# A change to a kernel

A Trainium2 kernel in Tile for eight cores. Each change is traced through the code before it is run; then its result is given, and at the end why.

## The inputs

From the reference program:

~~~python
kernel_name = 'mk_xattn_ffn_d1_seqx_r8_a23d23'
~~~

The reference program's inputs, by name, type and shape, before any split over the cores:

~~~text
x: bfloat16 [32, 64, 128]
ctx_1024: bfloat16 [32, 64, 128]
fside_BxSx3_0: bfloat16 [32, 64, 3]
L0_xattn_Wq: bfloat16 [128, 128]
L0_xattn_bq: bfloat16 [128]
L0_xattn_Wk: bfloat16 [128, 128]
L0_xattn_bk: bfloat16 [128]
L0_xattn_Wv: bfloat16 [128, 128]
L0_xattn_bv: bfloat16 [128]
L0_xattn_Wo: bfloat16 [128, 128]
L0_xattn_bo: bfloat16 [128]
L0_xattn_dist_emb: bfloat16 [33, 16]
L0_ffn_gate_wi: bfloat16 [128, 512]
L0_ffn_gate_bi: bfloat16 [512]
L0_ffn_gate_wo: bfloat16 [512, 128]
L0_ffn_gate_bo: bfloat16 [128]
L0_ffn_exp_wi: bfloat16 [8, 128, 512]
L0_ffn_exp_bi: bfloat16 [8, 512]
L0_ffn_exp_wo: bfloat16 [8, 512, 128]
L0_ffn_exp_bo: bfloat16 [8, 128]
~~~

## The kernel

This version passes the check below.

~~~python
import math
import ml_dtypes
import numpy as np
from concourse import bass, mybir
BF = mybir.dt.bfloat16
F16 = mybir.dt.float16
F32 = mybir.dt.float32
I32 = mybir.dt.int32
ACTF = mybir.ActivationFunctionType
ALU = mybir.AluOpType
AX = mybir.AxisListType
ET = mybir.EngineType
SELU_L = 1.0507009873554805
SELU_A = 1.6732632423543772
NB = 4
L = 64
D = 128
H = 16
HD = 8
E = 8
F = 512
FC = 4
NTOK = NB * L
C = 32
ISQ = 1.0 / math.sqrt(HD)
def input_shard_spec():
    ax = ("core_a", "core_b", "hbm")
    return {
        "x": (ax, None, None),
        "ctx_1024": (ax, None, None),
        "fside_BxSx3_0": (ax, None, None),
    }
def _consts():
    p = np.arange(128)
    thr = ((p % 32) + 1.0) ** 2 * (25.0 / 1024.0)
    h8 = (p[:, None] // HD) % 8 == np.arange(8)[None, :]
    mks = p[:, None] // 32 == np.arange(4)[None, :]
    iota = np.broadcast_to(np.arange(1, C + 1) - 64.0, (128, C))
    return np.concatenate(
        [thr[:, None], -(thr * (1 - 2.0 ** -21))[:, None], mks, h8, iota], axis=1
    ).astype(np.float32)
def bc(ap, axis, n):
    v = ap.unsqueeze(axis)
    shape = list(v.shape)
    shape[axis] = n
    return v.to_broadcast(shape)
def kernel(tc, ins, outs):
    nc = tc.nc
    out = outs[0]
    x, ctx, fs = ins["x"], ins["ctx_1024"], ins["fside_BxSx3_0"]
    de = ins["L0_xattn_dist_emb"]
    colf_d = nc.inline_tensor(_consts(), name="c_colf")
    DVE, ACT, PE, POOL = nc.vector, nc.scalar, nc.tensor, nc.gpsimd
    with (
        tc.sbuf_pool(name="c", bufs=1) as cp,
        tc.sbuf_pool(name="w", bufs=3) as wp,
        tc.psum_pool(name="ps", bufs=4) as pp,
        tc.manual_schedule(),
    ):
        def ct_(shape, dt, name):
            return cp.tile(shape, dt, name=name)
        def bank(name, pool=pp, tag="s"):
            return pool.tile([128, 512], F32, name=name, tag=tag)
        pq = ct_([128, 2, L, 3], BF, "pq")
        pk = ct_([128, 2, 3], BF, "pk")
        xt = ct_([128, 2, D], BF, "xt")
        xp = ct_([128, 2, D], BF, "xp")
        ct = ct_([128, 2, D], BF, "ct")
        colf = ct_([128, 14 + C], F32, "colf")
        Wq, Wk, Wv, Wo = [ct_([D, D], BF, n) for n in ("Wq", "Wk", "Wv", "Wo")]
        emb = ct_([128, 2 * H], BF, "emb")
        bz = ct_([128, 9, D], BF, "bz")
        brow = bz[:, 0:4, :]
        gbo, gbi, ebi, ebo, e0 = [bz[:, 4 + i, :] for i in range(5)]
        gwi = ct_([D, F], BF, "gwi")
        gwo = ct_([D, FC, D], BF, "gwo")
        ewi = ct_([D, E, F], BF, "ewi")
        ewo = ct_([D, E, FC, D], BF, "ewo")
        z = ct_([128, 512], BF, "z")
        DVE.memset(z[:], 0.0)
        DVE.memset(bz[:].rearrange("p a b -> p (a b)"), 0.0)
        DVE.memset(e0[0:1], 1.0)
        e0c = bc(e0, 1, 2)
        def pairv(ap):
            return ap[:, :, :].rearrange("b s d -> (b s) d").rearrange("(a p) d -> p a d", p=128)
        fsf = fs[:, :, :].rearrange("b k c -> (b k c)")
        sld, gld = nc.sync.dma_start, nc.gpsimd.dma_start
        n3 = L * 3
        fsb = fsf.rearrange("(a b f) -> b a f", b=2, f=n3)
        pqv = [pq[64 * hb:64 * hb + 64].rearrange("p a k c -> p a (k c)") for hb in range(2)]
        sld(out=pk[:], in_=fsf.rearrange("(a p c) -> p a c", p=128, c=3))
        sld(out=pqv[0], in_=bc(fsb[0], 0, 64))
        sld(out=xt[:], in_=pairv(x))
        sld(out=ct[:], in_=pairv(ctx))
        sld(out=Wk[:], in_=ins["L0_xattn_Wk"][:, :])
        sld(out=Wv[:], in_=ins["L0_xattn_Wv"][:, :])
        sld(out=colf[:], in_=colf_d[:, :])
        sld(out=Wq[:], in_=ins["L0_xattn_Wq"][:, :])
        sld(out=brow[0:1, 2, :], in_=ins["L0_xattn_bv"][:].unsqueeze(0))
        sld(out=brow[0:1, 0, :], in_=ins["L0_xattn_bq"][:].unsqueeze(0))
        sld(out=Wo[:], in_=ins["L0_xattn_Wo"][:, :])
        sld(out=gwi[:], in_=ins["L0_ffn_gate_wi"][:, :])
        sld(out=gwo[:], in_=ins["L0_ffn_gate_wo"][:, :].rearrange("(c p) h -> p c h", c=FC))
        sld(out=brow[0:1, 3, :], in_=ins["L0_xattn_bo"][:].unsqueeze(0))
        sld(out=gbi[0:FC], in_=ins["L0_ffn_gate_bi"][:].rearrange("(c p) -> c p", c=FC))
        sld(out=gbo[0:1], in_=ins["L0_ffn_gate_bo"][:].unsqueeze(0))
        sld(out=ebi[0:E * FC], in_=ins["L0_ffn_exp_bi"][:, :].rearrange("e (c p) -> (e c) p", c=FC))
        sld(out=ebo[0:E], in_=ins["L0_ffn_exp_bo"][:, :])
        sld(out=xp[:].rearrange("p a d -> p (a d)"), in_=x[:, :, :].rearrange("b s d -> (b s d)").rearrange("(p f) -> p f", p=128))
        for g in range(2):
            e2 = slice(4 * g, 4 * g + 4)
            sld(out=ewi[:, e2, :], in_=ins["L0_ffn_exp_wi"][e2, :, :].rearrange("e h f -> h e f"))
            sld(out=ewo[:, e2], in_=ins["L0_ffn_exp_wo"][e2, :, :].rearrange("e (c p) h -> p e c h", c=FC))
        lna = ct_([128, 1], F32, "lna")
        DVE.memset(lna[:], math.log(SELU_A))
        dummy = ct_([1, 1], F32, "dummy")
        ACT.activation(out=dummy[:], in_=lna[0:1, :], func=ACTF.Exp)
        mhalf = ct_([128, 2], F32, "mhalf")
        DVE.memset(mhalf[:], -0.5)
        vm = ct_([128, NB, 8, 18], F16, "vm")
        QB = ct_([128, 2, 2, 128], F16, "QB")
        DVE.memset(vm[:].rearrange("p a b c -> p (a b c)"), 0.0)
        DVE.memset(QB[:].rearrange("p a b c -> p (a b c)"), 0.0)
        for c in range(2):
            DVE.memset(vm[64 * c:64 * c + 64, :, :, 16 + c], 1.0)
        def heat(tile, n, w=512):
            for _ in range(n):
                PE.matmul(tile[:, 0:w], lhsT=z[:, 0:128], rhs=z[:, 0:w], start=True, stop=True, skip_group_check=True)
        one = ct_([128, 128], BF, "one")
        gld(out=pqv[1], in_=bc(fsb[1], 0, 64))
        POOL.memset(one[:], 1.0)
        id2 = ct_([128, 64], F16, "id2")
        POOL.affine_select(out=id2[:], in_=one[:, 0:64], pattern=[[-1, 64]], compare_op=ALU.is_equal, fill=0.0, base=0, channel_multiplier=1)
        POOL.affine_select(out=id2[:], in_=id2[:], pattern=[[-1, 64]], compare_op=ALU.not_equal, fill=1.0, base=-64, channel_multiplier=1)
        sel_w = ct_([128, L, 32], F16, "sel_w")
        ACT.copy(out=sel_w[:, 32:64], in_=bc(id2[:, 32:64], 2, 32))
        DVE.tensor_copy(out=sel_w[:, 0:32], in_=bc(id2[:, 0:32], 2, 32))
        ident = ct_([128, 128], BF, "ident")
        POOL.affine_select(out=ident[:], in_=one[:], pattern=[[-1, 128]], compare_op=ALU.is_equal, fill=0.0, base=0, channel_multiplier=1)
        gld(out=brow[0:1, 1, :], in_=ins["L0_xattn_bk"][:].unsqueeze(0))
        gld(out=emb[:], in_=bass.AP(de[:, :].tensor, 0, [[0, 4], [H, 32], [1, 2 * H]]))
        id16 = ct_([128, 128], F16, "id16")
        POOL.tensor_copy(out=id16[:], in_=ident[:])
        def mm(o, lhsT, rhs, start=False, stop=True):
            PE.matmul(o, lhsT=lhsT, rhs=rhs, start=start, stop=stop, skip_group_check=True)
        warm = bank("warm")
        heat(warm, 8)
        dif = ct_([128, 2, 3, L], F32, "dif")
        DVE.tensor_tensor(out=dif[:].rearrange("p a c k -> p a k c"), in0=pq[:], in1=bc(pk[:], 2, L), op=ALU.subtract)
        sq = ct_([128, 2, 3, L], F32, "sq")
        ACT.activation(out=sq[:], in_=dif[:], func=ACTF.Square)
        mv1 = ct_([128, 2, 2], F32, "mv1")
        rs1 = ct_([128, 2], F32, "rs1")
        st = [wp.tile([128, 6], F32, name="st") for _ in range(2)]
        for i in range(2):
            DVE.bn_stats(out=st[i][:], in_=xt[:, i, :])
        for i in range(2):
            DVE.bn_aggr(out=mv1[:, i, :], in_=st[i][:])
        s2 = ct_([128, 2, L], F32, "s2")
        DVE.tensor_tensor(out=s2[:], in0=sq[:, :, 0, :], in1=sq[:, :, 1, :], op=ALU.add)
        ve1 = ct_([128, 2], F32, "ve1")
        DVE.tensor_scalar(out=ve1[:], in0=mv1[:, :, 1], scalar1=1e-5, scalar2=None, op0=ALU.add)
        POOL.tensor_tensor(out=rs1[:], in0=ve1[:], in1=mhalf[:], op=ALU.pow)
        DVE.tensor_tensor(out=s2[:], in0=s2[:], in1=sq[:, :, 2, :], op=ALU.add)
        tp = pp.tile([128, 2, 128], BF, name="tp", tag="s")
        for i in range(2):
            PE.transpose(tp[:, i, :], ct[:, i, :], ident[:])
        ctT = ct_([128, NTOK], BF, "ctT")
        ACT.copy(out=ctT[:], in_=tp[:].rearrange("p a b -> p (a b)"))
        psk = bank("psk")
        mm(psk[:, 0:256], brow[:, 1, :], e0c, start=True)
        mm(psk[:, 0:256], Wk[:], ctT[:])
        kTs = ct_([128, 2, 2, L], F16, "kTs")
        psv = pp.tile([128, NB, D], F32, name="psv", tag="s")
        for b in range(NB):
            for c in range(2):
                mm(psv[64 * c:64 * c + 64, b, :], ctT[:, L * b:L * b + L], Wv[:], start=(b == 0))
        mm(psv[:], e0, bc(brow[:, 2, :], 1, NB))
        hl = ct_([128, 2, 2, L], F16, "hl")
        hs = ct_([128, 2, L], F16, "hs")
        DVE.tensor_scalar(out=hs[64:128], in0=s2[64:128], scalar1=30.0, scalar2=None, op0=ALU.min)
        DVE.tensor_scalar(out=hl[0:64, :, 0, :], in0=s2[0:64], scalar1=30.0, scalar2=None, op0=ALU.min)
        ACT.copy(out=hl[0:64, :, 1, :], in_=hs[64:128])
        for hh in range(2):
            for hb in range(2):
                ACT.copy(out=kTs[64 * hb:64 * hb + 64, hh], in_=psk[64 * hh:64 * hh + 64, 0:256].rearrange("p (a b k) -> p b a k", a=2, b=2)[:, hb])
        DVE.scalar_tensor_tensor(out=hl[64:128, :, 1, :], in0=s2[64:128], scalar=30.0, in1=hs[64:128], op0=ALU.min, op1=ALU.subtract)
        DVE.scalar_tensor_tensor(out=hl[64:128, :, 0, :], in0=s2[0:64], scalar=30.0, in1=hl[0:64, :, 0, :], op0=ALU.min, op1=ALU.subtract)
        KM = ct_([128, 8, 2, 2, L], F16, "KM")
        def kmask(eng, h):
            eng.tensor_scalar(out=KM[:, h].rearrange("p a b k -> p (a b k)"), in0=kTs[:].rearrange("p a b k -> p (a b k)"), scalar1=colf[:, 6 + h:7 + h], scalar2=None, op0=ALU.mult)
        embd = ct_([128, H], F32, "embd")
        POOL.tensor_tensor(out=embd[:], in0=emb[:, H:2 * H], in1=emb[:, 0:H], op=ALU.subtract)
        ebD = ct_([128, 4, H], F16, "ebD")
        POOL.tensor_tensor(out=ebD[:], in0=bc(embd[:], 1, 4), in1=bc(colf[:, 2:6], 2, H), op=ALU.mult)
        ebA = ct_([128, 4, H], F16, "ebA")
        POOL.tensor_scalar(out=ebA[:], in0=ebD[:], scalar1=0.5, scalar2=None, op0=ALU.mult)
        xn = ct_([128, 2, D], F16, "xn")
        for i in range(2):
            DVE.tensor_scalar(out=xn[:, i, :], in0=xt[:, i, :], scalar1=mv1[:, i, 0:1], scalar2=rs1[:, i:i + 1], op0=ALU.subtract, op1=ALU.mult)
        sel_tiles = {}
        def sel(st):
            pr, jq = st // 4, st % 4
            ps = pp.tile([128, 4, 128], F32, name="selp", tag="s")
            for jj in range(4):
                j = 4 * jq + jj
                mm(ps[:, jj, :], sel_w[:, 4 * j:4 * j + 4, :].rearrange("p a b -> p (a b)"), hl[:, pr, :, :].rearrange("p a b -> p (a b)"), start=True)
            sel_tiles[st] = ps
        oh_tiles = {}
        def step(st, act):
            oh = wp.tile([128, 4, 128], BF, name="oh", bufs=5)
            ps = sel_tiles[st]
            if act:
                ACT.activation(out=oh[:], in_=ps[:], func=ACTF.Sign, bias=colf[:, 1:2])
                oh_tiles[st] = (oh, ebA)
            else:
                DVE.tensor_scalar(out=oh[:], in0=ps[:], scalar1=colf[:, 0:1], scalar2=-0.5, op0=ALU.is_ge, op1=ALU.add)
                oh_tiles[st] = (oh, ebD)
        oT = ct_([128, 2, 128], F16, "oT")
        P = [wp.tile([128, H, L], F16, name="P") for _ in range(2)]
        pT = [wp.tile([128, 8, 128], F16, name="pT") for _ in range(2)]
        with tc.psum_pool(name="pb", bufs=2) as pb:
            S = [pb.tile([128, L, H], F32, name="S", tag="S") for _ in range(2)]
            def bias(st):
                pr, jq = st // 4, st % 4
                oh, eb = oh_tiles[st]
                for jj in range(4):
                    j = 4 * jq + jj
                    mm(S[pr][:, 4 * j:4 * j + 4, :].rearrange("p k h -> p (k h)"), oh[:, jj, :], eb[:].rearrange("p a h -> p (a h)"), start=(j % 8 == 0), stop=False)
            def scores(pr):
                for kh in range(2):
                    for hh in range(2):
                        mm(S[pr][:, 32 * kh:32 * kh + 32, 8 * hh:8 * hh + 8], QB[:, hh, pr, :],
                           KM[:, :, hh, pr, 32 * kh:32 * kh + 32].rearrange("p h k -> p k h"), stop=False)
            nm = {}
            def rowmax(pr):
                t = wp.tile([128, H], BF, name="nm", bufs=2)
                DVE.tensor_reduce(out=t[:], in_=S[pr][:].rearrange("p k h -> p h k"), axis=AX.X, op=ALU.max, negate=True)
                nm[pr] = t
            def submax(pr):
                for kh in range(2):
                    mm(S[pr][:, 32 * kh:32 * kh + 32, :].rearrange("p k h -> p (k h)"), ident[:], bc(nm[pr][:], 1, 32))
            def expo(pr, q):
                hs_ = slice(8 * q, 8 * q + 8)
                ACT.activation(out=P[pr][:, hs_, :], in_=S[pr][:, :, hs_].rearrange("p k h -> p h k"), func=ACTF.Exp)
            def ptrans(pr, q, n):
                b = bank("pt")
                heat(b, n)
                pt = b[:].bitcast(F16)[:, 0:512].rearrange("p (a b) -> p a b", b=128)
                for hp in range(4):
                    h0 = 8 * q + 2 * hp
                    PE.transpose(pt[:, hp, :], P[pr][:, h0:h0 + 2, :].rearrange("p a b -> p (a b)"), id16[:])
                return pt
            def pevac(pr, q, pt, eng):
                eng(out=pT[pr][:, 4 * q:4 * q + 4, :], in_=pt)
            def pvmm(pr, q, po):
                v = po[:, 0:144].rearrange("p (a c) -> p a c", c=18)
                for hp in range(4 * q, 4 * q + 4):
                    for hb in range(2):
                        mm(v[64 * hb:64 * hb + 64, hp, :], pT[pr][:, hp, 64 * hb:64 * hb + 64], vm[:, 2 * pr + hb, hp, :], start=(hp == 0))
            sel(0)
            step(0, True)
            tp = pp.tile([128, 2, 128], F16, name="tp", tag="s")
            for i in range(2):
                PE.transpose(tp[:, i, :], xn[:, i, :], id16[:])
            xnT = ct_([128, NTOK], F16, "xnT")
            ACT.copy(out=xnT[:], in_=tp[:].rearrange("p a b -> p (a b)"))
            sel(1)
            step(1, False)
            for c in range(2):
                ACT.copy(
                    out=vm[64 * c:64 * c + 64, :, :, 8 * c:8 * c + 8],
                    in_=psv[64 * c:64 * c + 64].rearrange("p b (hp two d) -> p b hp two d", two=2, d=8)[:, :, :, c, :])
            for h in range(3):
                kmask(POOL, h)
            for h in range(3, 6):
                kmask(DVE, h)
            sel(2)
            step(2, True)
            psq = [bank("psq") for _ in range(2)]
            for t in psq:
                mm(t[:, 0:256], Wq[:], xnT[:], start=True)
                mm(t[:, 0:256], brow[:, 0, :], e0c)
            for hb in range(2):
                for hh in range(2):
                    src = psq[hb][64 * hh:64 * hh + 64, 0:256].rearrange("p (a b k) -> p b a k", a=2, b=2)[:, hb]
                    dst = QB[64 * hb:64 * hb + 64, hh, :, 64 * hb:64 * hb + 64]
                    if hb == 0:
                        ACT.activation(out=dst, in_=src, func=ACTF.Copy, scale=ISQ)
                    else:
                        DVE.tensor_scalar(out=dst, in0=src, scalar1=ISQ, scalar2=None, op0=ALU.mult)
            for h in range(6, 8):
                kmask(DVE, h)
            bias(0)
            bias(1)
            sel(3)
            step(3, False)
            sel(4)
            step(4, True)
            bias(2)
            sel(5)
            step(5, False)
            sel(6)
            step(6, True)
            scores(0)
            bias(3)
            sel(7)
            step(7, True)
            rowmax(0)
            bias(4)
            bias(5)
            bias(6)
            scores(1)
            bias(7)
            submax(0)
            rowmax(1)
            expo(0, 0)
            expo(0, 1)
            b0 = bank("pt")
            heat(b0, 1)
            submax(1)
            pt0 = ptrans(0, 0, 0)
            pevac(0, 0, pt0, DVE.tensor_copy)
            expo(1, 0)
            expo(1, 1)
            pt1 = ptrans(0, 1, 0)
            pevac(0, 1, pt1, DVE.tensor_copy)
            pt2 = ptrans(1, 0, 0)
            po0 = bank("po")
            pvmm(0, 0, po0)
            pvmm(0, 1, po0)
            pevac(1, 0, pt2, DVE.tensor_copy)
            pt3 = ptrans(1, 1, 0)
        def attn_rc(v):
            rc = wp.tile([128, 8, 2], F32, name="rc")
            DVE.reciprocal(out=rc[:], in_=v[:, :, 16:18])
            return rc
        def attn_on(v, rc):
            on = wp.tile([128, H, HD], F16, name="on")
            DVE.tensor_tensor(out=on[:].rearrange("p (a c) d -> p a c d", c=2), in0=v[:, :, 0:16].rearrange("p a (c d) -> p a c d", c=2), in1=bc(rc[:], 3, HD), op=ALU.mult)
            return on
        def attn_out(pr, on):
            pst = pp.tile([128, 128], F16, name="pst", tag="s")
            PE.transpose(pst[:], on[:].rearrange("p a b -> p (a b)"), id16[:])
            ACT.copy(out=oT[:, pr, :], in_=pst[:])
        def oproj_pre(pr, n, pool):
            pw = bank("pw", pool, "w")
            heat(pw, n)
            mm(pw[:, 0:128], e0, brow[:, 3, :], start=True)
            mm(pw[:, 0:128], ident[:], xt[:, pr, :])
            return pw
        mv2 = ct_([128, 2, 2], F32, "mv2")
        rs2 = ct_([128, 2], F32, "rs2")
        xc = ct_([128, 2, D], F16, "xc")
        yn = ct_([128, 2, D], F16, "yn")
        ynT = ct_([128, 2, 128], F16, "ynT")
        bos = ct_([128, D], BF, "bos")
        bos8 = ct_([128, D], BF, "bos8")
        wvg = gwi[:].rearrange("p (c f) -> p f c", c=FC)
        def ln2_bn(pr, pw):
            st_ = wp.tile([128, 6], F32, name="st")
            DVE.bn_stats(out=st_[:], in_=pw[:, 0:128])
            return st_
        def ln2_rs(pr, st_):
            DVE.bn_aggr(out=mv2[:, pr, :], in_=st_[:])
            ve = wp.tile([128, 1], F32, name="ve")
            DVE.tensor_scalar(out=ve[:], in0=mv2[:, pr, 1:2], scalar1=1e-5, scalar2=None, op0=ALU.add)
            POOL.tensor_tensor(out=rs2[:, pr:pr + 1], in0=ve[:], in1=mhalf[:, 0:1], op=ALU.pow)
        def ln2_center(pr, pw):
            DVE.tensor_scalar(out=xc[:, pr, :], in0=pw[:, 0:128], scalar1=mv2[:, pr, 0:1], scalar2=None, op0=ALU.subtract)
        def ln2_diag(pr):
            dg = wp.tile([128, 128], F16, name="dg")
            DVE.tensor_scalar(out=dg[:], in0=id16[:], scalar1=rs2[:, pr:pr + 1], scalar2=None, op0=ALU.mult)
            return dg
        def ln2_T(pr, dg, n):
            pst = bank("pyn")
            heat(pst, n)
            mm(pst[:, 0:128], xc[:, pr, :], dg[:], start=True)
            ACT.copy(out=ynT[:, pr, :], in_=pst[:, 0:128])
        def ln2_yn(pr):
            POOL.tensor_scalar(out=yn[:, pr, :], in0=xc[:, pr, :], scalar1=rs2[:, pr:pr + 1], scalar2=None, op0=ALU.mult)
        pc = tc.psum_pool(name="pc", bufs=2)
        with pc as pc:
            def gate_pre(pr, n, pool=pc, tag="h"):
                ph = [bank("ph", pool, tag) for _ in range(2)]
                heat(ph[0], n)
                for a in range(2):
                    mm(ph[a][:, 0:256], gbi, bc(ident[:, 2 * a:2 * a + 2], 2, 128), start=True)
                return ph
            def gate_mm(pr, ph):
                for c in range(FC):
                    mm(ph[c // 2][:, 128 * (c % 2):128 * (c % 2) + 128], wvg[:, :, c], ynT[:, pr, :])
            def gate_exp(pr, ph, a):
                ex = wp.tile([128, 256], F16, name="ex2", bufs=4)
                ACT.activation(out=ex[:], in_=ph[a][:, 0:256], func=ACTF.Exp, bias=lna[:])
                return ex
            def gate_relu(pr, ph, a):
                rl = wp.tile([128, 256], F16, name="rl2", bufs=4)
                DVE.tensor_scalar(out=rl[:], in0=ph[a][:, 0:256], scalar1=0.0, scalar2=None, op0=ALU.max)
                return rl
            def gate_em(pr, ex):
                em = [wp.tile([128, 256], F16, name="em2", bufs=4) for _ in range(2)]
                for a in range(2):
                    DVE.tensor_scalar(out=em[a][:], in0=ex[a][:], scalar1=SELU_A, scalar2=-SELU_A, op0=ALU.min, op1=ALU.add)
                return em
            def gate_out(pr, rl, em, n):
                pg = bank("pg")
                heat(pg, n)
                mm(pg[:, 0:128], e0, bos[:], start=True)
                for src, c in [(rl, 2), (rl, 3), (rl, 0), (rl, 1), (em, 0), (em, 1), (em, 2), (em, 3)]:
                    mm(pg[:, 0:128], src[c // 2][:, 128 * (c % 2):128 * (c % 2) + 128], gwo[:, c, :])
                return pg
            POOL.tensor_scalar(out=bos[:], in0=gbo, scalar1=1.0 / SELU_L, scalar2=None, op0=ALU.mult)
            POOL.tensor_scalar(out=bos8[:], in0=ebo, scalar1=1.0 / SELU_L, scalar2=None, op0=ALU.mult)
            v0 = po0[:, 0:144].rearrange("p (a c) -> p a c", c=18)
            rc0 = attn_rc(v0)
            DVE.tensor_copy(out=pT[1][:, 4:8, :], in_=pt3)
            on0 = attn_on(v0, rc0)
            pw0 = oproj_pre(0, 0, pc)
            pw1 = oproj_pre(1, 0, pc)
            ph0 = gate_pre(0, 0)
            po1 = bank("po")
            pvmm(1, 0, po1)
            pvmm(1, 1, po1)
            attn_out(0, on0)
            v1 = po1[:, 0:144].rearrange("p (a c) -> p a c", c=18)
            rc1 = attn_rc(v1)
            on1 = attn_on(v1, rc1)
            mm(pw0[:, 0:128], oT[:, 0, :], Wo[:])
            attn_out(1, on1)
            bn0 = ln2_bn(0, pw0)
            ln2_rs(0, bn0)
            ln2_center(0, pw0)
            mm(pw1[:, 0:128], oT[:, 1, :], Wo[:])
            bn1 = ln2_bn(1, pw1)
            dg0 = ln2_diag(0)
            ln2_rs(1, bn1)
            ln2_center(1, pw1)
            ln2_T(0, dg0, 2)
            ph1 = gate_pre(1, 0, pp, "s")
            pe = [bank("pe", pc, "w") for _ in range(2)]
            def pev(g):
                return pe[g][:].rearrange("p (e c s) -> p e c s", e=4, c=FC)
            for g in range(2):
                mm(pe[g][:], ebi, bc(ident[:, 16 * g:16 * g + 16], 2, C), start=True)
            gate_mm(0, ph0)
            dg1 = ln2_diag(1)
            ex0a = gate_exp(0, ph0, 0)
            rl0b = gate_relu(0, ph0, 1)
            ln2_T(1, dg1, 1)
            ex0b = gate_exp(0, ph0, 1)
            rl0a = gate_relu(0, ph0, 0)
            gate_mm(1, ph1)
            ln2_yn(0)
            ln2_yn(1)
            em0 = gate_em(0, (ex0a, ex0b))
            ex1a = gate_exp(1, ph1, 0)
            rl1b = gate_relu(1, ph1, 1)
            pg0 = gate_out(0, (rl0a, rl0b), em0, 0)
            ex1b = gate_exp(1, ph1, 1)
            rl1a = gate_relu(1, ph1, 0)
            em1 = gate_em(1, (ex1a, ex1b))
            pg1 = gate_out(1, (rl1a, rl1b), em1, 0)
            mk = ct_([128, 2, E], BF, "mk")
            Pm = ct_([128, 2, E, C], F16, "Pm")
            PmW = ct_([128, 2, E, C], BF, "PmW")
            we = ct_([128, 2, E], F32, "we")
            m8 = ct_([128, 2, 8], F32, "m8")
            den = ct_([128, 2], F32, "den")
            lg = ct_([128, 2, E], F32, "lg")
            rden = ct_([128, 2], F32, "rden")
            idE = ct_([128, E, C], BF, "idE")
            tri = ct_([128, 128], BF, "tri")
            POOL.affine_select(out=tri[:], in_=one[:], pattern=[[1, 128]], compare_op=ALU.is_ge, fill=0.0, base=0, channel_multiplier=-1)
            POOL.affine_select(out=tri[:], in_=tri[:], pattern=[[1, 128]], compare_op=ALU.not_equal, fill=-63.0, base=0, channel_multiplier=-1)
            POOL.tensor_copy(out=idE[:], in_=bc(ident[:, 0:E], 2, C))
            def route_mask(i, pg):
                DVE.max(out=m8[:, i, :], in_=pg[:, 0:128])
                ACT.copy(out=lg[:, i, :], in_=pg[:, 0:E])
                DVE.tensor_scalar(out=mk[:, i, :], in0=lg[:, i, :], scalar1=m8[:, i, 1:2], scalar2=None, op0=ALU.is_ge)
            def route_pos(i):
                ppos = bank("ppos")
                mm(ppos[:, 0:E], tri[:], mk[:, i, :], start=True)
                if i == 1:
                    mm(ppos[:, 0:E], one[:], mk[:, 0, :])
                return ppos
            def route_slots(i, ppos):
                DVE.tensor_tensor(out=Pm[:, i], in0=bc(colf[:, 14:14 + C], 1, E), in1=bc(ppos[:, 0:E], 2, C), op=ALU.is_equal)
            def route_w(i, pg):
                DVE.tensor_tensor(out=den[:, i:i + 1], in0=m8[:, i, 0:1], in1=m8[:, i, 1:2], op=ALU.add)
                DVE.reciprocal(out=rden[:, i:i + 1], in_=den[:, i:i + 1])
                DVE.tensor_scalar(out=we[:, i, :], in0=lg[:, i, :], scalar1=rden[:, i:i + 1], scalar2=SELU_L, op0=ALU.mult, op1=ALU.mult)
                POOL.tensor_tensor(out=PmW[:, i], in0=Pm[:, i], in1=bc(we[:, i, :], 2, C), op=ALU.mult)
            route_mask(0, pg0)
            ppos0 = route_pos(0)
            route_mask(1, pg1)
            ppos1 = route_pos(1)
            route_slots(0, ppos0)
            py = []
            oTp = oT[:].rearrange("p a t -> p (a t)").rearrange("p (t two) -> p two t", two=2)
            for i in range(2):
                t = bank("py", pc, "h")
                mm(t[:, 0:128], e0, brow[:, 3, :], start=True)
                mm(t[:, 0:128], ident[:], xp[:, i, :])
                mm(t[:, 0:128], oTp[:, i, :], Wo[:])
                py.append(t)
            pxg = [bank("pxg") for _ in range(2)]
            for g in range(2):
                mm(pxg[g][:, 0:128], yn[:, 0, :], Pm[:, 0, 4 * g:4 * g + 4, :].rearrange("p e s -> p (e s)"), start=True)
            route_slots(1, ppos1)
            for g in range(2):
                mm(pxg[g][:, 0:128], yn[:, 1, :], Pm[:, 1, 4 * g:4 * g + 4, :].rearrange("p e s -> p (e s)"))
            xg = ct_([128, 2, 4, C], F16, "xg")
            DVE.tensor_copy(out=xg[:, 0].rearrange("p a b -> p (a b)"), in_=pxg[0][:, 0:128])
            ACT.copy(out=xg[:, 1].rearrange("p a b -> p (a b)"), in_=pxg[1][:, 0:128])
            route_w(0, pg0)
            route_w(1, pg1)
            for g in range(2):
                for e4 in range(4):
                    e = 4 * g + e4
                    wv = ewi[:, e, :].rearrange("p (c f) -> p f c", c=FC)
                    for c in range(FC):
                        mm(pev(g)[:, e4, c, :], wv[:, :, c], xg[:, g, e4, :])
            pog = []
            for g in range(2):
                po = bank("pog")
                mm(po[:, 0:128], idE[:, 4 * g:4 * g + 4, :].rearrange("p a b -> p (a b)"), bos8[:], start=True)
                pog.append(po)
            def ffn2(g, h, last):
                hv = h[:].rearrange("p (e c s) -> p e c s", e=4, c=FC)
                for e4 in range(4):
                    e = 4 * g + e4
                    for c in range(FC):
                        mm(pog[g][32 * e4:32 * e4 + 32, 0:128], hv[:, e4, c, :], ewo[:, e, c, :])
            ex, em, rl = [[wp.tile([128, 512], F16, name=n + "e", bufs=2) for _ in range(2)] for n in ("ex", "em", "rl")]
            for g in range(2):
                ACT.activation(out=ex[g][:], in_=pe[g][:], func=ACTF.Exp, bias=lna[:])
            ACT.activation(out=rl[1][:], in_=pe[1][:], func=ACTF.Relu)
            DVE.tensor_scalar(out=em[0][:], in0=ex[0][:], scalar1=SELU_A, scalar2=-SELU_A, op0=ALU.min, op1=ALU.add)
            DVE.scalar_tensor_tensor(out=rl[0][:], in0=pe[0][:], scalar=0.0, in1=em[0][:], op0=ALU.max, op1=ALU.add)
            DVE.tensor_scalar(out=em[1][:], in0=ex[1][:], scalar1=SELU_A, scalar2=-SELU_A, op0=ALU.min, op1=ALU.add)
            pmt = pp.tile([128, 2, 2, 128], BF, name="pmt", tag="s")
            for i in range(2):
                for g in range(2):
                    PE.transpose(pmt[:, g, i, :], PmW[:, i, 4 * g:4 * g + 4, :].rearrange("p e s -> p (e s)"), ident[:])
            PmT = ct_([128, 2, NTOK], BF, "PmT")
            ACT.copy(out=PmT[:], in_=pmt[:].rearrange("p g i t -> p g (i t)"))
            og = ct_([128, 2, D], F16, "og")
            ffn2(0, rl[0], True)
            ffn2(1, rl[1], False)
            ffn2(1, em[1], True)
            DVE.tensor_copy(out=og[:, 0, :], in_=pog[0][:, 0:128])
            ACT.copy(out=og[:, 1, :], in_=pog[1][:, 0:128])
            for g in range(2):
                for i in range(2):
                    mm(py[i][:, 0:128], PmT[:, g, :].rearrange("p (t two) -> p two t", two=2)[:, i, :], og[:, g, :])
            y = ct_([128, 2 * D], BF, "y")
            DVE.tensor_copy(out=y[:, 0:D], in_=py[0][:, 0:128])
            ACT.copy(out=y[:, D:2 * D], in_=py[1][:, 0:128])
        every = ct_([128, 8, 2 * D], BF, "every")
        with tc.collective(replica_groups=[list(range(8))], shared_outs=[every[:]], sems=1) as cc:
            (recv,) = cc.sems
            cc.remote_dma_broadcast_einops(every[:], y[:], remote_sem=recv, repeat="R p f -> S p R f")
            cc.wait_inc(recv, 16, acquire=[every[:]])
        ov = out[:, :, :].rearrange("b s d -> (b s d)").rearrange("(r p f) -> p r f", r=8, p=128)
        nc.sync.dma_start(out=ov, in_=every[:])
~~~

## The check

Each version is built for the chip and then run in the instruction-level simulator with its race detector on. The run must end, and the outputs must be finite and agree with the reference within bounds. A version can fail by a data race, a semaphore race, a deadlock, NaN or inf, wrong values, a read of memory that it has not written, or a refusal by the build. The simulator fills memory that was never written with NaN and refuses most reads of bytes that still belong to an earlier tile. Tile gives a tile its slot at its first write; tiles of one tag take their slots in the order in which the code first writes them, while other ready work may be reordered; a deadlock over slots is found when the kernel is built.

## Change 1, to the kernel above

~~~diff
--- before.py
+++ after.py
@@ -35,7 +35,7 @@
     thr = ((p % 32) + 1.0) ** 2 * (25.0 / 1024.0)
     h8 = (p[:, None] // HD) % 8 == np.arange(8)[None, :]
     mks = p[:, None] // 32 == np.arange(4)[None, :]
-    iota = np.broadcast_to(np.arange(1, C + 1) - 64.0, (128, C))
+    iota = np.broadcast_to(np.arange(1, C + 1) - 512.0, (128, C))
     return np.concatenate(
         [thr[:, None], -(thr * (1 - 2.0 ** -21))[:, None], mks, h8, iota], axis=1
     ).astype(np.float32)
@@ -461,7 +461,9 @@
             rl1a = gate_relu(1, ph1, 0)
             em1 = gate_em(1, (ex1a, ex1b))
             pg1 = gate_out(1, (rl1a, rl1b), em1, 0)
-            mk = ct_([128, 2, E], BF, "mk")
+            mk = ct_([128, 2, E], F16, "mk")
+            pos = ct_([128, 2, E], F32, "pos")
+            cnt = ct_([1, 1], I32, "cnt")
             Pm = ct_([128, 2, E, C], F16, "Pm")
             PmW = ct_([128, 2, E, C], BF, "PmW")
             we = ct_([128, 2, E], F32, "we")
@@ -470,9 +472,9 @@
             lg = ct_([128, 2, E], F32, "lg")
             rden = ct_([128, 2], F32, "rden")
             idE = ct_([128, E, C], BF, "idE")
-            tri = ct_([128, 128], BF, "tri")
+            tri = ct_([128, 128], F16, "tri")
             POOL.affine_select(out=tri[:], in_=one[:], pattern=[[1, 128]], compare_op=ALU.is_ge, fill=0.0, base=0, channel_multiplier=-1)
-            POOL.affine_select(out=tri[:], in_=tri[:], pattern=[[1, 128]], compare_op=ALU.not_equal, fill=-63.0, base=0, channel_multiplier=-1)
+            POOL.affine_select(out=tri[:], in_=tri[:], pattern=[[1, 128]], compare_op=ALU.not_equal, fill=-511.0, base=0, channel_multiplier=-1)
             POOL.tensor_copy(out=idE[:], in_=bc(ident[:, 0:E], 2, C))
             def route_mask(i, pg):
                 DVE.max(out=m8[:, i, :], in_=pg[:, 0:128])
@@ -511,10 +513,17 @@
             for g in range(2):
                 mm(pxg[g][:, 0:128], yn[:, 1, :], Pm[:, 1, 4 * g:4 * g + 4, :].rearrange("p e s -> p (e s)"))
             xg = ct_([128, 2, 4, C], F16, "xg")
+            pcnt = bank("pcnt")
+            for i in range(2):
+                mm(pcnt[:, 0:E], one[:], mk[:, i, :], start=(i == 0))
+            ACT.copy(out=pos[:, 0, :], in_=ppos0[:, 0:E])
+            ACT.copy(out=pos[:, 1, :], in_=ppos1[:, 0:E])
             DVE.tensor_copy(out=xg[:, 0].rearrange("p a b -> p (a b)"), in_=pxg[0][:, 0:128])
             ACT.copy(out=xg[:, 1].rearrange("p a b -> p (a b)"), in_=pxg[1][:, 0:128])
             route_w(0, pg0)
             route_w(1, pg1)
+            DVE.tensor_reduce(out=cnt[:], in_=pcnt[0:1, 0:E], axis=AX.X, op=ALU.max)
+            over = nc.values_load(cnt[0:1, 0:1], min_val=0, max_val=NTOK, skip_runtime_bounds_check_because="a count of at most 256 tokens, used in one comparison only")
             for g in range(2):
                 for e4 in range(4):
                     e = 4 * g + e4
@@ -554,6 +563,35 @@
             for g in range(2):
                 for i in range(2):
                     mm(py[i][:, 0:128], PmT[:, g, :].rearrange("p (t two) -> p two t", two=2)[:, i, :], og[:, g, :])
+            with tc.If(over > C):
+                with tc.For_i(0, NTOK // C - 1):
+                    DVE.tensor_scalar(out=pos[:], in0=pos[:], scalar1=-float(C), scalar2=None, op0=ALU.add)
+                    DVE.tensor_tensor(
+                        out=Pm[:], in0=bc(bc(colf[:, 14:14 + C], 1, E), 1, 2), in1=bc(pos[:], 3, C), op=ALU.is_equal)
+                    DVE.tensor_tensor(out=PmW[:], in0=Pm[:], in1=bc(we[:], 3, C), op=ALU.mult)
+                    for g in range(2):
+                        for i in range(2):
+                            mm(pe[g][:, 0:128], yn[:, i, :], Pm[:, i, 4 * g:4 * g + 4, :].rearrange("p e s -> p (e s)"), start=(i == 0))
+                        DVE.tensor_copy(out=xg[:, g].rearrange("p a b -> p (a b)"), in_=pe[g][:, 0:128])
+                    for i in range(2):
+                        for g in range(2):
+                            PE.transpose(pmt[:, g, i, :], PmW[:, i, 4 * g:4 * g + 4, :].rearrange("p e s -> p (e s)"), ident[:])
+                    DVE.tensor_copy(out=PmT[:], in_=pmt[:].rearrange("p g i t -> p g (i t)"))
+                    for g in range(2):
+                        mm(pe[g][:], ebi, bc(ident[:, 16 * g:16 * g + 16], 2, C), start=True)
+                        for e4 in range(4):
+                            e = 4 * g + e4
+                            wv = ewi[:, e, :].rearrange("p (c f) -> p c f", c=FC)
+                            for c in range(FC):
+                                mm(pev(g)[:, e4, c, :], wv[:, c, :], xg[:, g, e4, :])
+                        ACT.activation(out=ex[g][:], in_=pe[g][:], func=ACTF.Exp, bias=lna[:])
+                        DVE.tensor_scalar(out=em[g][:], in0=ex[g][:], scalar1=SELU_A, scalar2=-SELU_A, op0=ALU.min, op1=ALU.add)
+                        DVE.scalar_tensor_tensor(out=rl[g][:], in0=pe[g][:], scalar=0.0, in1=em[g][:], op0=ALU.max, op1=ALU.add)
+                        mm(pog[g][:, 0:128], idE[:, 4 * g:4 * g + 4, :].rearrange("p a b -> p (a b)"), bos8[:], start=True)
+                        ffn2(g, rl[g], True)
+                        DVE.tensor_copy(out=og[:, g, :], in_=pog[g][:, 0:128])
+                        for i in range(2):
+                            mm(py[i][:, 0:128], PmT[:, g, :].rearrange("p (t two) -> p two t", two=2)[:, i, :], og[:, g, :])
             y = ct_([128, 2 * D], BF, "y")
             DVE.tensor_copy(out=y[:, 0:D], in_=py[0][:, 0:128])
             ACT.copy(out=y[:, D:2 * D], in_=py[1][:, 0:128])
~~~

### Trace

**Step 1. The hunks in order.**
- Hunk 1: the `iota` columns of `colf` move from `c+1-64` to `c+1-512`.
- Hunk 2: `mk` becomes F16. New constants-pool tiles: `pos` [128,2,8] F32 and `cnt` [1,1] I32.
- Hunk 3: `tri` becomes F16 and its diagonal fill becomes -511.
- Hunk 4: a new PSUM tile `pcnt` (pool `pp`, tag `s`, 4 slots), two matmuls, two ACT copies of `ppos0`/`ppos1`, a max reduce into `cnt`, and `values_load` into `over`.
- Hunk 5: a `tc.If(over > C)` around `tc.For_i(0, 7)`. It rewrites `pos`, `Pm`, `PmW`, `pe`, `xg`, `pmt`, `PmT`, `ex`, `em`, `rl`, `pog`, `og`, and accumulates into `py`.

**Step 2. Do the new slot numbers agree?** For a selected token the sum through `tri` is the count of earlier selected tokens plus -511. Rank 0 gives -511, and `iota[0]` is 1-512 = -511. Rank 31 gives -480, and `iota[31]` is 32-512 = -480. An unselected token gives 0 to 255, which matches nothing. In the loop `pos` falls by 32 a trip, so after trip 0 rank 32 sits at -511, after trip 3 rank 128 does, and after the seventh trip rank 224 does. Unselected values reach at least -224, still above -480. The ranges stay apart.

**Step 3. Is -511 held exactly?** The value needs nine significant bits, which F16 holds and BF16 would not. The tile declaration `tri = ct_([128, 128], F16, "tri")` settles this, and `mk` holds only 0 and 1. In `route_pos(1)` and `pcnt`, BF16 `one` meets F16 `mk`. The two operands are both 2-byte types, and the existing `mm(pw0[:, 0:128], oT[:, 0, :], Wo[:])` pairs F16 with BF16 in a version that builds. PSUM sums stay in fp32.

**Step 4. Do the slots of tag `s` run out at `pcnt`?** First writes run `pg0`, `pg1`, `ppos0`, `ppos1`, `pxg[0]`, `pxg[1]`, `pcnt`, `pog`, `pog`, `pmt`. `pg0` and `pg1` are finished after `route_mask`, since `route_w` reads `m8` and `lg`, so `pxg` may take their slots. When `pcnt` is first written, `ppos0`, `ppos1` and both `pxg` occupy all four. The releases come from `ACT.copy(out=pos[:, 0, :], in_=ppos0[:, 0:E])` and the `xg` copies, which are written later in the code. None of them depends on `pcnt`. The `ppos0` copy waits on the `ppos0` matmul and not on `pcnt`, so it is ready work that may go ahead and free a slot. No cycle is formed by these dependencies; what `manual_schedule` does to that freedom is not printed.

**Step 5. The count and its load.** `mm(pcnt[:, 0:E], one[:], mk[:, i, :], start=(i == 0))` sums both halves, so every partition holds the eight expert counts. `DVE.tensor_reduce(out=cnt[:], in_=pcnt[0:1, 0:E], ...)` reads PSUM on VectorE, which the Trainium skill's PSUM page allows, and writes an SBUF integer. It is a max, so no low-precision sum is made. `cnt` is written before `values_load` reads it. The signature of `values_load` is not printed, so its arguments are left undecided.

**Step 6. First lines of the loop.** `bc(bc(colf[:, 14:14 + C], 1, E), 1, 2)` gives [128,2,8,32]. `bc(pos[:], 3, C)` gives the same shape, as do `Pm` and `bc(we[:], 3, C)`. The operands are SBUF on VectorE. `pos` was written whole by the two ACT copies. The shapes are consistent.

**Step 7. Gather and transpose in the loop.** `pe[g][:, 0:128]` receives lhsT `yn[:, i, :]` [128,128] and rhs [128,128], with start on i = 0. That is one accumulation group in one bank, then it is copied to `xg[:, g]`, also 128 columns. `pmt[:, g, i, :]` takes 128×128 BF16 from `PmW` with `ident`, and nothing accumulates there. Both fit.

**Step 8. The expert matmul in the loop.** The view is `wv = ewi[:, e, :].rearrange("p (c f) -> p f c", c=FC)`. `ewi[:, e, :]` is [128,512], so with c = 4 the split has f = 128 and `wv` is [128, 128, 4], in the order p, f, c. The loop then writes `mm(pev(g)[:, e4, c, :], wv[:, c, :], xg[:, g, e4, :])`.

Is the index on the right axis? `wv[:, c, :]` fixes f = c and leaves the four-long c axis. For e4 = 0, c = 0 the stationary operand is [128, 4], columns 0, 128, 256 and 384 of expert 0. For c = 3 it is columns 3, 131, 259 and 387. For g = 1, e4 = 3 the shape is again [128,4]. The straight-line version earlier uses `wv[:, :, c]`, which is [128,128].

A matmul computes `lhsT.T @ rhs`, per the Trainium skill's TensorE page. Here that is [4,128] times [128,32], giving [4,32]. The output is `pev(g)[:, e4, c, :]`, where `pe[g][:]` has 128 partitions viewed as "p e c s", so it is [128,32]. Four output rows do not fill 128 partitions. The operand shapes contradict each other for all 32 expert and chunk pairs.

**Step 9. Can the contradiction stay hidden in an untaken branch?** The `If` is a runtime branch. The Python body is traced while the kernel is built, so this `mm` is formed whether or not an expert holds more than 32 tokens. A shape check on matmul operands would therefore meet it at build. Were no check made, a taken branch would produce wrong hidden rows, and an untaken branch would do no harm.

**Step 10. The rest of the loop.** The `ebi` matmul restarts the `pe[g]` bank before the expert matmuls accumulate. `pog[g]` is restarted by the `idE` matmul with `start=True`, then `ffn2(g, rl[g], True)` adds to it, with `rl[g]` already holding relu plus `em[g]`. `py[i]` is never restarted in the loop, so each trip adds to the running result, as the accumulation needs. The `scalar_tensor_tensor` has one PSUM input, `pe[g]`, and one SBUF input. Nothing else contradicts here.

**Step 11. Weighing.** The slot question of Step 4 closes on the independence of the copies. The only contradiction found is `wv[:, c, :]`, a [128,4] stationary operand against a 128-partition output. It arises when the body is traced, ahead of any scheduling or simulation, and on every schedule. The forecast is a refusal by the build at that matmul. The remaining doubt is whether the builder compares these sizes, since the printed lines do not show its check.

Verdict before the run: the build refuses it (chance of passing: 7 in 100).

### Result

The version passed the check.

## Why change 1 passed

A near version deadlocked:

~~~text
concourse.bass_interp.DeadlockException: Deadlock detected!
Tile pmt_691 (needed by I-692, InstMatmult from kernel.py::554) is waiting for a slot of tag 's' of pool 'ps' (bufs=4); all of that tag's slots are held by pog_675, pog_677, pxg_612, pxg_613.
If the tiles on a line above must be live at the same time, raise bufs= for their tag or give some of them another tag.
Core 0, ins I-693, InstMatmult from kernel.py::554 deadlocked waiting for instruction I-692, InstMatmult from kernel.py::554 to start in instruction I-693
Core 0, ins I-694, InstMatmult from kernel.py::554 deadlocked waiting for instruction I-692, InstMatmult from kernel.py::554 to start in instruction I-694
[cut]
~~~

From that version to this one:

~~~diff
--- before.py
+++ after.py
@@ -572,11 +572,10 @@
                     for g in range(2):
                         for i in range(2):
-                            mm(pxg[g][:, 0:128], yn[:, i, :], Pm[:, i, 4 * g:4 * g + 4, :].rearrange("p e s -> p (e s)"), start=(i == 0))
-                        DVE.tensor_copy(out=xg[:, g].rearrange("p a b -> p (a b)"), in_=pxg[g][:, 0:128])
-                    pmt2 = pxg[0][:].bitcast(BF)[:, 0:512].rearrange("p (g i t) -> p g i t", g=2, i=2)
+                            mm(pe[g][:, 0:128], yn[:, i, :], Pm[:, i, 4 * g:4 * g + 4, :].rearrange("p e s -> p (e s)"), start=(i == 0))
+                        DVE.tensor_copy(out=xg[:, g].rearrange("p a b -> p (a b)"), in_=pe[g][:, 0:128])
                     for i in range(2):
                         for g in range(2):
-                            PE.transpose(pmt2[:, g, i, :], PmW[:, i, 4 * g:4 * g + 4, :].rearrange("p e s -> p (e s)"), ident[:])
-                    DVE.tensor_copy(out=PmT[:], in_=pmt2.rearrange("p g i t -> p g (i t)"))
+                            PE.transpose(pmt[:, g, i, :], PmW[:, i, 4 * g:4 * g + 4, :].rearrange("p e s -> p (e s)"), ident[:])
+                    DVE.tensor_copy(out=PmT[:], in_=pmt[:].rearrange("p g i t -> p g (i t)"))
                     for g in range(2):
                         mm(pe[g][:], ebi, bc(ident[:, 16 * g:16 * g + 16], 2, C), start=True)
~~~

The weakest place is the slot count of tag `s` when `pmt` is first written. `pog` twice must stay live into the loop, because `mm(pog[g][:, 0:128], idE...` and `ffn2(g, rl[g], True)` write both again there. `pmt` is the third such tile. Four slots therefore leave one over, and at least one of the two `pxg` tiles must be finished.

Both are: their last reads are the `xg` copies before the loop. The loop gathers into `pe[g][:, 0:128]`, whose two tiles sit in pool `pc`, tag `w`, and it transposes into `pmt` itself.

The near version wrote `mm(pxg[g][:, 0:128], ...)` and built `pmt2` from `pxg[0]` inside the loop. Both `pxg` tiles then lived past the first write of `pmt`. The message lists exactly those holders: `pog_675`, `pog_677`, `pxg_612`, `pxg_613`, with `pmt_691` waiting. The later loop work could not release them first.

The deciding rule, which the holders listed in the message bear out, is that a tile holds its slot until its last access, and `bufs=4` caps tag `s`.

Reusing `pe` is sound: its old contents have been read into `ex` and `rl`, and the `ebi` matmul restarts the bank after the `xg` copy.

On a chip. No chip run of this version is shown, and a pass in the simulator leaves that open.

The trace in hindsight. Step 8 went wrong by misquoting the change. The added line is `wv = ewi[:, e, :].rearrange("p (c f) -> p c f", c=FC)`; the trace put in the straight-line order `p f c`. With the printed order `wv` is [128, 4, 128], so `wv[:, c, :]` is [128, 128], the same columns that `wv[:, :, c]` picks in the straight-line code. Each product is [128, 32] and fits `pev(g)[:, e4, c, :]`. Rereading the added line would have shown it. Steps 9 and 11 rest on that error, so their refusal falls too.

Step 4 stopped at `pcnt`. It listed `pog`, `pog`, `pmt` but never asked which tag `s` tiles the loop keeps live, which is where the near version failed. Steps 7 and 10 looked at `pe`, `pmt` and `pog` for shape and accumulation only, never for how long their slots are held.

To carry over. When a late loop reuses PSUM tiles, count per tag, at each first write ahead of it, the tiles still held (those that stay live into the loop among them) plus the one being written against `bufs`, also where the loop does not use that one. Copy a rearrange from the changed line itself before judging an index into it.
